# A change to a kernel

A Trainium2 kernel in raw Bass. Each change is traced through the code before it is run; then its result is given, and at the end why.

## The inputs

The reference program's inputs, by name, type and shape:

~~~text
x: float32 [8, 1024, 256]
adj: float32 [8, 1024, 1024]
L0_gnn_W: float32 [256, 512]
L1_gnn_Wv: float32 [256, 256]
L1_gnn_bv: float32 [256]
L1_gnn_aw: float32 [512, 1]
L1_gnn_ab: float32 [1]
L1_gnn_Wk: float32 [3, 256, 256]
L1_gnn_bk: float32 [3, 256]
L2_gnn_W1: float32 [256, 256]
L2_gnn_b1: float32 [256]
L2_gnn_W2: float32 [256, 256]
L2_gnn_b2: float32 [256]
L2_gnn_W3: float32 [256, 256]
L2_gnn_b3: float32 [256]
L3_gnn_Wq: float32 [256, 256]
L3_gnn_bq: float32 [256]
L3_gnn_Wk: float32 [256, 256]
L3_gnn_bk: float32 [256]
L3_gnn_Wv: float32 [256, 256]
L3_gnn_bv: float32 [256]
L3_gnn_Wo: float32 [256, 256]
L3_gnn_bo: float32 [256]
~~~

## The kernel

This version passes the check below. Parts that the changes do not touch are left out, as marked.

~~~python
from contextlib import ExitStack
import concourse.bass as bass
from concourse import mybir
F32 = mybir.dt.float32
F32R = mybir.dt.float32r
ALU = mybir.AluOpType
ACT = mybir.ActivationFunctionType
AX = mybir.AxisListType
P = 128
def build_program(nc: bass.Bass, d: dict, out: bass.AP):
    B, N, F = d["x"].shape
    NT = N // P
    FT = F // P
    HALVES = N // 512
    TPH = NT // HALVES
    H = 8
    HD = F // H
    G = P // HD
    UNITS = NT * H
    EPS_DEG, EPS_ROW, EPS_LN = 1e-6, 1e-12, 1e-5
    SLOPE = 0.2
    LAG = 2
    QSCALE = 2.0 * HD ** -0.5
    STACK = 3 * HD
    COPIES = 2 * G * HALVES
    W_L0X, W_L0G, W_K0, W_K1, W_K2, W_G1, W_G2, W_G3, W_Q, W_K, W_V, W_O = range(12)
    BLOCKS = NT // 2
    PAIRS = NT // 2
    x_units = lambda layer, half: [("x", layer, half, ft) for ft in range(FT)]
    halves_of = lambda name, t: [(name, t, half) for half in range(HALVES)]
    adj_units = lambda *js: sum([halves_of("adj", j) for j in js], [])
    TP_L0 = adj_units(0, 1) + x_units(0, 0) + adj_units(2, 3) + x_units(0, 1) + adj_units(4, 5, 6, 7)
    TP_L1 = x_units(1, 0) + x_units(1, 1) + [("al", t) for t in range(NT)]
    TP_ORDER = TP_L0 + TP_L1 + sum([x_units(layer, half) for layer in (2, 3) for half in range(HALVES)], [])
    tp = {unit: n for n, unit in enumerate(TP_ORDER)}
    TP_UNITS = len(TP_ORDER)
    def banks_of(n, unit):
        if n < len(TP_L0):
            return ((4, 5, 2, 3)[n % 4],)
        if unit[0] == "al":
            return ((6, 7), (4, 5))[unit[1] % 2]
        return (4 + n % 2,)
    BANKS = [banks_of(n, unit) for n, unit in enumerate(TP_ORDER)]
    FREED = [max([m + 1 for m in range(n) if set(BANKS[m]) & set(BANKS[n])], default=0) for n in range(TP_UNITS)]
    QK = [(1, 0, 0), (1, 1, 0), (0, 0, 0), (1, 0, 1), (1, 1, 1), (0, 1, 0), (0, 0, 1), (0, 1, 1)]
    PR_ORDER = ([("g", k) for k in range(PAIRS)] + [("layer 0", t) for t in range(NT)] +
                [("sj", 0), ("si", 0), ("v", 0), ("v", 1), ("sj", 1)] + [("v", k) for k in range(2, PAIRS)] + [("si", 1)] +
                [("z", k) for k in range(PAIRS)] + [("h", t) for t in range(NT)] +
                [(f"conv {c}", k) for c in range(3) for k in range(PAIRS)] +
                [("qk", part) for part in QK] + [("values", k) for k in range(PAIRS)])
    pr = {unit: n for n, unit in enumerate(PR_ORDER)}
    PR_UNITS = len(PR_ORDER)
    x_d = d["x"].rearrange("b (t p) f -> b p t f", p=P)
    adj_d = d["adj"].rearrange("b (t p) m -> b t p m", p=P)
    out_d = out.rearrange("b (t p) f -> b t p f", p=P)
    x3_d = nc.dram_tensor("x3_spill", [NT, P, F], F32, kind="Internal").ap()
    t_d = nc.dram_tensor("t_spill", [2, NT, P, N], F32, kind="Internal").ap()
    with ExitStack() as ctx:
        def sb(name, shape, dt=F32, stack=ctx):
            return stack.enter_context(nc.sbuf_tensor(name, shape, dt))
        def sem(name):
            return ctx.enter_context(nc.semaphore(name))
# ... lines 63 to 79 left out
        xn = sb("xn", [P, NT, F])
# ... lines 81 to 112 left out
        ctx.enter_context(nc.sbuf_tensor("t_area", [P, 2 * NT * N], F32))
# ... lines 114 to 127 left out
        ctx.enter_context(nc.sbuf_tensor("u_area", [P, 4 * NT * F], F32))
# ... lines 129 to 137 left out
            qk0_hi = sb("qk0_hi", [P, 2, N], F32R, s)
# ... lines 139 to 141 left out
        ctx.enter_context(nc.sbuf_tensor("r_area", [P, 4 * N], F32))
        ps = ctx.enter_context(nc.psum_tensor("ps", [P, 8, 512], F32))
        ACC, TP, PR = 0, 4, 6
# ... lines 145 to 148 left out
        def p_half(u, half):
            if half == 0:
                return pt_0[:, u % P0SLOTS, :, :]
            k = (u + P1SLOTS - 2) % P1SLOTS
            return pt_1[:, k, :, :] if k < P1SLOTS - 2 else pt_2[:, k - (P1SLOTS - 2), :, :]
# ... lines 154 to 171 left out
        pr_full = sem("pr_full")
        pr_act = sem("pr_act")
        pr_free = sem("pr_free")
# ... lines 175 to 191 left out
        var_ready = sem("var_ready")
        rstd_ready = sem("rstd_ready")
        neg_mean = sem("neg_mean")
        xr_biased = sem("xr_biased")
        shift_ready = sem("shift_ready")
        ln_done = sem("ln_done")
        spilled = sem("spilled")
        qk_hi = sem("qk_hi")
        stacked = [sem(f"stacked{g}") for g in range(G)]
        copies_full = sem("copies_full")
        copies_act = sem("copies_act")
        copies_dve = sem("copies_dve")
        s_full = sem("s_full")
# ... lines 205 to 221 left out
        def tp_bank(n):
            return ps[:, BANKS[n][0], :]
        def nth(b, per, n):
            return b * per + n
        def qk_place(part, staged, kept):
            ft, m, half = part
            return (staged[:, m * N + half * 512:m * N + (half + 1) * 512] if ft == 1 else
                    kept[:, m, half * 512:(half + 1) * 512])
        def copies_place(n):
            h, m, half = n // 4, n // 2 % 2, n % 2
            return (q_stack, k_stack)[m][0:STACK, h, half * 512:(half + 1) * 512]
        def tp_x(layer, half):
            return tp["x", layer, half, 0]
        def tp_a(layer, j):
            return tp["adj", j, 0]
        def al_pair(t):
            first = BANKS[tp["al", t]][0]
            return ps[:, first:first + 2, :].rearrange("p h (j i) -> p (h j) i", i=P)
        AF_L0, AF_P2, AF_C1, AF_C2, AF_C3, AF_PER = 0, NT, 2 * NT, 2 * NT + 4, 2 * NT + 8, 3 * NT + 8
        U_G, U_V, U_Z, U_C, U_PER = 0, 4, 4 + PAIRS, 4 + 2 * PAIRS, 4 + 5 * PAIRS
        LN_PER = 4 * NT
        block = ctx.enter_context(nc.Block())
        @block.sync
        def _(sp):
# ... lines 246 to 264 left out
            for h in range(2):
                sp.dma_start(xn[:, TPH * h:TPH * (h + 1), :], x_d[0, :, TPH * h:TPH * (h + 1), :]).then_inc(x_in[h], 16)
            for t in range(NT):
                sp.dma_start(adjn[:, t, :], adj_d[0, t]).then_inc(adj_in[t], 16)
            def element(b, last):
# ... lines 270 to 275 left out
                    at = slice(2 * k * P, 2 * (k + 1) * P)
                    sp.wait_ge(acc_full, nth(b, AF_PER, AF_P2 + 2 * k + 2))
                    for n, kept in enumerate((t_hi, t_lo)):
                        sp.dma_start(f32(kept[:, :, at]), t_d[n, :, :, at].rearrange("j p n -> p j n")).then_inc(t_in[k], 16)
                for t in range(NT):
                    sp.wait_ge(ln_done, nth(b, LN_PER, 2 * NT + t + 1))
                    sp.dma_start(x3_d[t], xn[:, t, :]).then_inc(spilled, 16)
                for g in range(G):
                    rows = slice(HD * g, HD * (g + 1))
                    for n in range(2):
                        if g == 0:
                            sp.wait_ge(pr_free, nth(b, PR_UNITS, pr["qk", (1, n, 1)] + 1))
                        at = slice(n * N, (n + 1) * N)
                        hi, lo = f32(u_hi[rows, at]), f32(u_lo[rows, at])
                        stack = q_stack if n == 0 else k_stack
                        for part, src in enumerate((hi, hi, lo) if n == 0 else (lo, hi, hi)):
                            sp.dma_start(f32(stack[HD * part:HD * (part + 1), G + g, :]), src).then_inc(stacked[g], 16)
                for g in range(G):
                    sp.wait_ge(stacked[g], nth(b, 16 * 6, 16 * 6))
                for t in range(NT):
                    if t == 0:
                        sp.wait_ge(spilled, nth(b, 16 * NT, 16 * NT))
                    if t >= 2:
                        store(b, t - 2)
                        sp.wait_ge(out_done[t % 2], nth(b, 8 * NT, 16 * (t // 2)))
                    sp.dma_start(xr[:, t % 2, :], x3_d[t]).then_inc(xr_in[t % 2], 16)
                    if not last:
                        sp.wait_ge(masked, nth(b, UNITS, H * (t + 1)))
                        sp.dma_start(adjn[:, t, :], adj_d[b + 1, t]).then_inc(adj_in[t], 16)
                if not last:
                    sp.wait_ge(ctx_done, nth(b, 2 * NT, 2 * NT))
                    for h in range(2):
                        sp.dma_start(xn[:, TPH * h:TPH * (h + 1), :],
                                     x_d[b + 1, :, TPH * h:TPH * (h + 1), :]).then_inc(x_in[h], 16)
                store(b, NT - 2)
                store(b, NT - 1)
# ... lines 312 to 314 left out
            def store(b, t):
                sp.wait_ge(ln_done, nth(b, LN_PER, 3 * NT + t + 1))
                sp.dma_start(out_d[b, t], xr[:, t % 2, :]).then_inc(out_done[t % 2], 16)
# ... lines 318 to 320 left out
        SET_LOADS = 16 * (1 + 1 + 3 + 5 + 2 + 2 + 4 + 4)
# ... lines 322 to 331 left out
            def layer_norm(b, layer):
                for t in range(NT):
                    norm_tile(b, layer, t)
            def norm_tile(b, layer, t):
                k = t % 4
                pool.wait_ge(stat_ready, nth(b, LN_PER, layer * NT + t + 1))
                pool.tensor_tensor(vare[:, k:k + 1], mv[:, k, 1:2], eps_ln[:, :], ALU.add).then_inc(var_ready, 1)
                pool.tensor_tensor(nmean[:, k:k + 1], zero[:, :], mv[:, k, 0:1], ALU.subtract).then_inc(neg_mean, 1)
                pool.wait_ge(var_ready, nth(b, LN_PER, layer * NT + t + 1))
                pool.tensor_tensor(rstd[:, k:k + 1], vare[:, k:k + 1], expo[:, 0:1], ALU.pow).then_inc(rstd_ready, 1)
                pool.wait_ge(neg_mean, nth(b, LN_PER, layer * NT + t + 1))
                pool.wait_ge(rstd_ready, nth(b, LN_PER, layer * NT + t + 1))
                pool.tensor_tensor(shift[:, k:k + 1], nmean[:, k:k + 1], rstd[:, k:k + 1],
                                   ALU.mult).then_inc(shift_ready, 1)
# ... lines 346 to 367 left out
        def _(pe):
            def three(dst, a_hi, a_lo, b_hi, b_lo, first, last, check=False):
                pe.matmul(dst, a_hi, b_hi, start=first, stop=False, skip_group_check=check)
                pe.matmul(dst, a_hi, b_lo, start=False, stop=False, skip_group_check=check)
                return pe.matmul(dst, a_lo, b_hi, start=False, stop=last, skip_group_check=check)
# ... lines 373 to 403 left out
            def tp_wait(b, n):
                if FREED[n]:
                    pe.wait_ge(tp_free, nth(b, TP_UNITS, FREED[n]))
            def transpose_x_half(b, layer, half):
                n = tp_x(layer, half)
                if layer == 0:
                    pe.wait_ge(x_in[half], nth(b, 16, 16))
                else:
                    pe.wait_ge(ln_done, nth(b, LN_PER, (layer - 1) * NT + TPH * (half + 1)))
                for ft in range(FT):
                    tp_wait(b, n)
                    for t in range(TPH):
                        last = pe.transpose(tp_bank(n)[:, t * P:(t + 1) * P],
                                            xn[:, TPH * half + t, ft * P:(ft + 1) * P], ident)
                    last.then_inc(tp_full, 1)
                    n += 1
            def transpose_adj(b, layer, j):
                for half in range(HALVES):
                    n = tp_a(layer, j) + half
                    tp_wait(b, n)
                    for t in range(TPH):
                        i = TPH * half + t
                        if layer == 0 and j == 0:
                            pe.wait_ge(adj_in[i], nth(b, 16, 16))
                        last = pe.transpose(tp_bank(n)[:, t * P:(t + 1) * P],
                                            adjn[:, i, j * P:(j + 1) * P], ident)
                    last.then_inc(tp_full, 1)
            def transpose_alpha(b, t):
                pe.wait_ge(al_ready, nth(b, NT, t + 1))
                if t == 0:
                    pe.wait_ge(pr_free, nth(b, PR_UNITS, pr["si", 1] + 1))
                tp_wait(b, tp["al", t])
                for j in range(NT):
                    last = pe.transpose(al_pair(t)[:, j, :], al(t)[:, j * P:(j + 1) * P], ident)
                last.then_inc(tp_full, 1)
            def project(dst, w, rows, a_hi=xt_hi, a_lo=xt_lo):
                for ft in range(FT):
                    last = three(dst, a_hi[:, ft, rows * P:(rows + 1) * P], a_lo[:, ft, rows * P:(rows + 1) * P],
                                 w_hi[:, w, ft, :], w_lo[:, w, ft, :], ft == 0, ft == FT - 1)
                return last
            def pr_bank(b, n):
                if n >= 2 and PR_ORDER[n - 2][0] == "z":
                    pe.wait_ge(pr_act, nth(b, NT + PAIRS, NT + PR_ORDER[n - 2][1] + 1))
                elif n >= 2 and PR_ORDER[n - 2][0] == "layer 0":
                    pe.wait_ge(pr_act, nth(b, NT + PAIRS, PR_ORDER[n - 2][1] + 1))
                elif n >= 2:
                    pe.wait_ge(pr_free, nth(b, PR_UNITS, n - 1))
                return ps[:, PR + n % 2, :]
            def project_pairs(b, name, w, rows_ready, pairs=range(PAIRS)):
                for k in pairs:
                    pe.wait_ge(*rows_ready(k))
                    dst = pr_bank(b, pr[name, k])
                    for s in range(2):
                        last = project(dst[:, s * F:(s + 1) * F], w, 2 * k + s)
                    last.then_inc(pr_full, 1)
            def rows_wait(b, name, j):
                if j % 2 == 0:
                    if name == "z":
                        pe.wait_ge(u_ready, nth(b, PAIRS, j // 2 + 1))
                    else:
                        pe.wait_ge(pr_free, nth(b, PR_UNITS, pr[name, j // 2] + 1))
            def transposed_product(dst, ft, j, half, first, last):
                return three(dst, uh[:, j, ft * P:(ft + 1) * P], ul[:, j, ft * P:(ft + 1) * P],
                             t_hi[:, j, half * 512:(half + 1) * 512], t_lo[:, j, half * 512:(half + 1) * 512],
                             first, last)
            def repeated(w, ft):
                return w[:, ft, 0:1].broadcast_to([P, P])
            def si_columns(b, half):
                dst = pr_bank(b, pr["si", half])
                for t in range(TPH):
                    rows = slice((TPH * half + t) * P, (TPH * half + t + 1) * P)
                    for ft in range(FT):
                        for part in (xt_hi, xt_lo):
                            last = pe.matmul(dst[:, 2 * t:2 * t + 2], part[:, ft, rows], wsi_pair[:, ft, :],
                                             start=(ft == 0 and part is xt_hi), stop=(ft == FT - 1 and part is xt_lo))
                last.then_inc(pr_full, 1)
            def xt_wait(b, layer):
                return lambda k: (tp_free, nth(b, TP_UNITS, tp_x(layer, k // (PAIRS // 2)) + 2))
            def row_product(b, t, af):
                name, k = {AF_L0: ("g", 0), AF_P2: ("z", NT), AF_C3: ("conv 2", 2 * NT)}[af]
                if t >= 4:
                    pe.wait_ge(acc_free, nth(b, 3 * NT, k + t - 3))
                for j in range(NT):
                    if t == 0:
                        rows_wait(b, name, j)
                    if t == 0 and af == AF_L0:
                        pe.wait_ge(tp_free, nth(b, TP_UNITS, tp_a(0, j) + 2))
                    last = three(ps[:, ACC + t % 4, 0:F], t_hi[:, j, t * P:(t + 1) * P], t_lo[:, j, t * P:(t + 1) * P],
                                 uh[:, j, :], ul[:, j, :], j == 0, j == NT - 1)
                last.then_inc(acc_full, 1)
            def stack_copies(b, n):
                h, m, half = n // 4, n // 2 % 2, n % 2
                if n >= 4:
                    pe.wait_ge(copies_dve if n % 2 else copies_act, nth(b, COPIES // 2, n // 2 - 1))
                at = slice(half * 512, (half + 1) * 512)
                block = lambda k, count: placer[:, (4 * h + k) * HD:(4 * h + k + count) * HD]
                dst = ps[0:STACK, ACC + n % 4, :]
                if m == 0:
                    pe.matmul(dst, block(2, 3), qk0_hi[:, 0, at], start=True, stop=False)
                    last = pe.matmul(dst, block(0, 3), qk0_lo[:, 0, at], start=False, stop=True)
                else:
                    pe.matmul(dst, block(1, 3), qk0_hi[:, 1, at], start=True, stop=False)
                    last = pe.matmul(dst, block(3, 3), qk0_lo[:, 1, at], start=False, stop=True)
                last.then_inc(copies_full, 1)
            def scores(b, u):
                qt, h = divmod(u, H)
                if u == 0:
                    pe.wait_ge(copies_act, nth(b, COPIES // 2, COPIES // 2))
                    pe.wait_ge(copies_dve, nth(b, COPIES // 2, COPIES // 2))
                if G <= u < 2 * G:
                    pe.wait_ge(stacked[u - G], nth(b, 16 * 6, 16 * 6))
                if u >= 2:
                    pe.wait_ge(masked, nth(b, UNITS, u - 1))
                for half in range(HALVES):
                    last = pe.matmul(ps[:, 2 * (u % 2) + half, :], q_stack[0:STACK, h, qt * P:(qt + 1) * P],
                                     k_stack[0:STACK, h, half * 512:(half + 1) * 512], start=True, stop=True)
                last.then_inc(s_full, 1)
            def transpose_p(b, u):
                pe.wait_ge(exp_done, nth(b, UNITS, u + 1))
                for half in range(HALVES):
                    if u >= 1:
                        pe.wait_ge(p_dve if half == 0 else p_act, nth(b, UNITS, u))
                    for t in range(TPH):
                        last = pe.transpose(ps[:, TP + half, t * P:(t + 1) * P],
                                            r[:, u % RSLOTS, (TPH * half + t) * P:(TPH * half + t + 1) * P], ident)
                    last.then_inc(p_full, 1)
            def context(b, grp, part):
                qt, g = divmod(grp, 2)
                if part == 0:
                    pe.wait_ge(p_dve, nth(b, UNITS, G * grp + G))
                    if grp == 0:
                        pe.wait_ge(pr_free, nth(b, PR_UNITS, PR_UNITS))
                    elif g == 0:
                        pe.wait_ge(c_raw, nth(b, NT, qt))
# ... lines 538 to 546 left out
            def spread_denominators(b, qt):
                pe.wait_ge(rp_ready, nth(b, NT, qt + 1))
                if qt >= 1:
                    pe.wait_ge(h_sum, nth(b, NT, qt))
                for g in range(2):
                    for hh in range(G):
                        h = g * G + hh
                        last = pe.matmul(ps[HD * hh:HD * (hh + 1), 7, g * P:(g + 1) * P],
                                         rprow[:, qt % 2, h:h + 1].broadcast_to([P, HD]), ident[:, :],
                                         start=True, stop=True, tile_position=(0, HD * hh))
                last.then_inc(rbc_full, 1)
            def output(b, qt):
                pe.wait_ge(c_ready, nth(b, NT, qt + 1))
                for g in range(2):
                    last = three(ps[:, 7, 0:F], c_hi[:, g, :], c_lo[:, g, :], w_hi[:, W_O, g, :], w_lo[:, W_O, g, :],
                                 g == 0, g == 1)
                last.then_inc(o_full, 1)
            pe.wait_ge(set_act, 12)
            for b in range(B):
# ... lines 566 to 617 left out
                for t in range(NT):
                    project(pr_bank(b, pr["h", t])[:, 0:F], W_K0, t).then_inc(pr_full, 1)
                    row_product(b, t, AF_P2)
                    if t == NT - 3:
                        transpose_x_half(b, 2, 0)
                project_pairs(b, "conv 0", W_G1, xt_wait(b, 2), range(2))
                transpose_x_half(b, 2, 1)
                project_pairs(b, "conv 0", W_G1, xt_wait(b, 2), range(2, PAIRS))
                pe.wait_ge(acc_free, nth(b, 3 * NT, 2 * NT))
                for half in range(HALVES):
                    for k in range(BLOCKS // 2 * half, BLOCKS // 2 * (half + 1)):
                        pe.wait_ge(t_in[k], nth(b, 32, 32))
                    for ft in range(FT):
# ... lines 631 to 634 left out
                        last.then_inc(acc_full, 1)
                h_wait = lambda c: (lambda k: (h_ready, nth(b, 8, 4 * c + (2 if k < NT // 4 else 4))))
                project_pairs(b, "conv 1", W_G2, h_wait(0))
                for half in range(HALVES):
                    for ft in range(FT):
# ... lines 640 to 643 left out
                        last.then_inc(acc_full, 1)
                project_pairs(b, "conv 2", W_G3, h_wait(1))
                for t in range(NT):
                    row_product(b, t, AF_C3)
                    if t == NT - 3:
                        transpose_x_half(b, 3, 0)
                for n, (ft, m, half) in enumerate(QK):
                    if n == 3:
                        transpose_x_half(b, 3, 1)
                    pe.wait_ge(tp_free, nth(b, TP_UNITS, tp_x(3, half) + 2))
                    dst = pr_bank(b, pr["qk", (ft, m, half)])
                    cols_h, w = slice(half * 512, (half + 1) * 512), (W_Q, W_K)[m]
                    for et in range(FT):
                        last = three(dst, w_hi[:, w, et, ft * P:(ft + 1) * P], w_lo[:, w, et, ft * P:(ft + 1) * P],
                                     xt_hi[:, et, cols_h], xt_lo[:, et, cols_h], et == 0, et == FT - 1)
                    last.then_inc(pr_full, 1)
                pe.wait_ge(pr_free, nth(b, PR_UNITS, pr["qk", QK[-1]] + 1))
                for n in range(COPIES):
                    stack_copies(b, n)
                scores(b, 0)
                for s in range(UNITS + 10):
                    if s + 1 < UNITS:
                        scores(b, s + 1)
                    if s < PAIRS:
                        project_pairs(b, "values", W_V, xt_wait(b, 3), range(s, s + 1))
                    if LAG <= s < UNITS + LAG:
                        transpose_p(b, s - LAG)
                    for part in range(2):
                        grp, late = divmod(s - 7 - 2 * part, G)
                        if late == 0 and 0 <= grp < 2 * NT:
                            context(b, grp, part)
                    if s >= 12 and (s - 12) % H == 0 and (s - 12) // H < NT:
# ... lines 676 to 679 left out
        def _(act):
# ... lines 681 to 683 left out
            for n, slot in enumerate((W_L0X, W_L0G, W_Q, W_K, W_V, W_O)):
                act.wait_ge(set_pe, n + 1)
                copy(w_hi[:, slot, :, :].rearrange("p k o -> p (k o)"), ps[:, TP + n % 2, :],
                     QSCALE if slot == W_Q else 1.0).then_inc(set_act, 1)
            copy(w_hi[:, W_K0:W_G3 + 1, :, :].rearrange("p w k o -> p (w k o)"),
                 st_nat[:, :, :, :].rearrange("p w k o -> p (w k o)")).then_inc(set_act, 1)
            copy(ones_2[:, :], ones[:, 0:2])
            for k in range(0, 4 * G * HD, P):
                copy(placer[:, k:k + P], ones[:, :], 0.0)
            copy(placer[:, 4 * G * HD:], ones[:, 0:2 * HD], 0.0).then_inc(set_act, 1)
            act.wait_ge(set_act, 8)
            for h in range(G):
# ... lines 696 to 712 left out
            def x_transposed(b, layer, half):
                for ft in range(FT):
                    n = tp_x(layer, half) + ft
                    act.wait_ge(tp_full, nth(b, TP_UNITS, n + 1))
                    copy(xt_hi[:, ft, half * 512:(half + 1) * 512], tp_bank(n)).then_inc(tp_hi, 1)
            def adj_transposed(b, layer, j):
                for half in range(HALVES):
                    n = tp_a(layer, j) + half
                    act.wait_ge(tp_full, nth(b, TP_UNITS, n + 1))
                    copy(t_hi[:, j, half * 512:(half + 1) * 512], tp_bank(n)).then_inc(tp_hi, 1)
            def rows_from_pr(b, name, pairs=range(PAIRS)):
                for k in pairs:
                    n = pr[name, k]
                    act.wait_ge(pr_full, nth(b, PR_UNITS, n + 1))
                    copy(u_hi[:, k * 512:(k + 1) * 512], ps[:, PR + n % 2, :]).then_inc(u_act, 1)
            def hidden(b, c, af):
                for k in range(2 * FT):
                    n, half, ft = 4 * c + k, k // FT, k % FT
                    act.wait_ge(acc_full, nth(b, AF_PER, af(k)))
                    if n >= 2:
                        act.wait_ge(h_ready, nth(b, 8, n - 1))
                    act.activation(ev[:, n % 2, 0:512], ps[:, ACC + k, :], ACT.Relu,
                                   bias=cols[:, c, ft:ft + 1]).then_inc(h_raw, 1)
                    act.wait_ge(h_raw, nth(b, 8, n + 1))
                    copy(xt_hi[:, ft, half * 512:(half + 1) * 512], ev[:, n % 2, 0:512]).then_inc(h_hi, 1)
            def normalise(b, layer, t):
                act.wait_ge(shift_ready, nth(b, LN_PER, layer * NT + t + 1))
                src, dst = (y[:, t % 4, :], xn[:, t, :]) if layer < 3 else (xr[:, t % 2, :], xr[:, t % 2, :])
                act.activation(dst, src, ACT.Identity, bias=shift[:, t % 4:t % 4 + 1],
                               scale=rstd[:, t % 4:t % 4 + 1]).then_inc(ln_done, 1)
            for b in range(B):
# ... lines 744 to 771 left out
                def scaled(t):
                    if t == TPH:
                        act.wait_ge(si_ready, nth(b, 2, 2))
                    act.activation(al(t), sj_row[:, :], ACT.Identity, bias=si_scaled[:, t:t + 1],
                                   scale=SLOPE).then_inc(e_scaled, 1)
                def exponential(t):
                    act.wait_ge(e_lin, nth(b, NT, t + 1))
                    act.activation(al(t), al(t), ACT.Exp).then_inc(e_exp, 1)
# ... lines 780 to 794 left out
                for k in range(NT // 2 + 1):
                    if k < NT // 2:
                        n = pr["z", k]
                        act.wait_ge(pr_full, nth(b, PR_UNITS, n + 1))
                        if k >= 2:
                            act.wait_ge(pr_free, nth(b, PR_UNITS, pr["z", k - 2] + 1))
                        copy(ev[:, k % 2, 0:512], ps[:, PR + n % 2, :]).then_inc(pr_act, 1)
                    if k >= 1:
                        act.wait_ge(pr_free, nth(b, PR_UNITS, pr["z", k - 1] + 1))
                        copy(u_hi[:, (k - 1) * 512:k * 512], ev[:, (k - 1) % 2, 512:1024]).then_inc(u_act, 1)
                for t in range(NT - 3):
                    normalise(b, 1, t)
# ... lines 807 to 817 left out
                rows_from_pr(b, "conv 2")
                for t in range(NT - 3):
                    normalise(b, 2, t)
                x_transposed(b, 3, 0)
                normalise(b, 2, NT - 3)
                normalise(b, 2, NT - 2)
                for k, part in enumerate(QK):
                    if k == 2:
                        normalise(b, 2, NT - 1)
                    if k == 3:
                        x_transposed(b, 3, 1)
                    ft, m, half = part
                    n = pr["qk", part]
                    act.wait_ge(pr_full, nth(b, PR_UNITS, n + 1))
                    act.activation(qk_place(part, u_hi, qk0_hi), ps[:, PR + n % 2, :], ACT.Identity,
                                   bias=cols[:, 2 + m, ft:ft + 1]).then_inc(qk_hi, 1)
                for n in range(0, COPIES, 2):
                    act.wait_ge(copies_full, nth(b, COPIES, n + 1))
                    copy(copies_place(n), ps[0:STACK, ACC + n % 4, :]).then_inc(copies_act, 1)
                for s in range(UNITS + 14):
                    if s >= 21 and (s - 21) % H == 0 and (s - 21) // H < NT:
                        normalise(b, 3, (s - 21) // H)
                    if LAG <= s < UNITS + LAG:
                        u = s - LAG
                        if u == 0:
# ... lines 843 to 845 left out
                        if u >= P1SLOTS:
                            act.wait_ge(ctx_done, nth(b, 2 * NT, (u - P1SLOTS) // G + 1))
                        copy(p_half(u, 1).rearrange("p t q -> p (t q)"), ps[:, TP + 1, :]).then_inc(p_act, 1)
                    if s < UNITS:
                        qt, h = divmod(s, H)
                        act.wait_ge(neg_max, nth(b, UNITS, s + 1))
                        if h == 0 and qt >= 2:
                            act.wait_ge(rp_ready, nth(b, NT, qt - 1))
                        act.activation(r[:, s % RSLOTS, :], r[:, s % RSLOTS, :], ACT.Exp, bias=nmax[:, s % 4:s % 4 + 1],
                                       accum_out=prow[:, qt % 2, h:h + 1]).then_inc(exp_done, 1)
                    if s >= 13 and (s - 13) % H == 0 and (s - 13) // H < NT:
                        qt = (s - 13) // H
                        act.wait_ge(rbc_full, nth(b, NT, qt + 1))
                        if qt >= 1:
                            act.wait_ge(c_raw, nth(b, NT, qt))
                        copy(rbc[:, :, :].rearrange("p g q -> p (g q)"), ps[:, 7, 0:2 * P]).then_inc(rbc_ready, 1)
                    if s >= 14 and (s - 14) % H == 0 and (s - 14) // H < NT:
                        qt = (s - 14) // H
                        act.wait_ge(c_raw, nth(b, NT, qt + 1))
                        if qt >= 1:
                            act.wait_ge(o_full, nth(b, NT, qt))
                        copy(c_hi[:, :, :], c_f[:, :, :]).then_inc(c_hi_ready, 1)
        @block.vector
        def _(dve):
# ... lines 870 to 877 left out
            dve.wait_ge(set_pe, 7)
            dve.tensor_copy(st_wvt[:, :, :].rearrange("p k o -> p (k o)"), ps[:, TP, :]).then_inc(set_dve, 1)
            dve.memset(st_ab[:, 1:2], 0.0).then_inc(set_dve, 1)
            dve.wait_ge(set_act, 7)
# ... lines 882 to 892 left out
            def alone():
                dve.sem_inc(passed, 1)
            def rest(dst, value, hi, done):
                dve.tensor_tensor(dst, value, f32(hi), ALU.subtract).then_inc(done, 1)
            def x_transposed(b, layer, half):
                for ft in range(FT):
                    n = tp_x(layer, half) + ft
                    at = slice(half * 512, (half + 1) * 512)
                    dve.wait_ge(tp_hi, nth(b, TP_UNITS, n + 1))
                    dve.tensor_tensor(xt_lo[:, ft, at], tp_bank(n), f32(xt_hi[:, ft, at]),
                                      ALU.subtract).then_inc(tp_free, 1)
            def adj_transposed(b, layer, j):
                for half in range(HALVES):
                    n = tp_a(layer, j) + half
                    at = slice(half * 512, (half + 1) * 512)
                    dve.wait_ge(tp_hi, nth(b, TP_UNITS, n + 1))
                    dve.tensor_tensor(t_lo[:, j, at], tp_bank(n), f32(t_hi[:, j, at]),
                                      ALU.subtract).then_inc(tp_free, 1)
            def rows_from_pr(b, name, u0, pairs=range(PAIRS)):
                for k in pairs:
                    n = pr[name, k]
                    at = slice(k * 512, (k + 1) * 512)
                    dve.wait_ge(u_act, nth(b, U_PER, u0 + k + 1))
                    dve.tensor_tensor(u_lo[:, at], ps[:, PR + n % 2, :], f32(u_hi[:, at]),
                                      ALU.subtract).then_inc(pr_free, 1)
            def tile_stats(b, layer, t):
                raw_stats(b, layer, t)
                mean_variance(b, layer, t)
            def raw_stats(b, layer, t):
                src = y[:, t % 4, :] if layer < 3 else xr[:, t % 2, :]
                if layer < 3:
                    dve.wait_ge(y_ready, nth(b, 3 * NT, layer * NT + t + 1))
                else:
                    dve.wait_ge(h_sum, nth(b, NT, t + 1))
                dve.bn_stats(stats[:, t % 4, :], src).then_inc(bn_raw, 1)
            def mean_variance(b, layer, t):
                dve.wait_ge(bn_raw, nth(b, LN_PER, layer * NT + t + 1))
                alone()
                dve.bn_aggr(mv[:, t % 4, :], stats[:, t % 4, :]).then_inc(stat_ready, 1)
            def y_free(b, layer, t):
                if t >= 4:
                    dve.wait_ge(ln_done, nth(b, LN_PER, layer * NT + t - 3))
            def relu_residual(b, layer, t):
                y_free(b, layer, t)
                dve.scalar_tensor_tensor(out=y[:, t % 4, :], in0=ev[:, t % 2, F:2 * F], scalar=0.0, in1=xn[:, t, :],
                                         op0=ALU.max, op1=ALU.add).then_inc(y_ready, 1)
            def si_half(b, half):
                n, rows = pr["si", half], slice(TPH * half, TPH * (half + 1))
                dve.wait_ge(pr_full, nth(b, PR_UNITS, n + 1))
                dve.tensor_reduce(si_col[:, rows], ps[:, PR + n % 2, 0:2 * TPH].rearrange("p (t k) -> p t k", k=2),
                                  AX.X, ALU.add).then_inc(pr_free, 1)
                dve.wait_ge(pr_free, nth(b, PR_UNITS, n + 1))
                dve.tensor_scalar(si_scaled[:, rows], si_col[:, rows], SLOPE, None, ALU.mult).then_inc(si_ready, 1)
            def hidden(b, c):
                for k in range(2 * FT):
                    n, half, ft = 4 * c + k, k // FT, k % FT
                    at = slice(half * 512, (half + 1) * 512)
                    dve.wait_ge(h_hi, nth(b, 8, n + 1))
                    rest(xt_lo[:, ft, at], ev[:, n % 2, 0:512], xt_hi[:, ft, at], h_ready)
            for b in range(B):
# ... lines 953 to 995 left out
                def linear(t):
                    dve.wait_ge(e_scaled, nth(b, NT, t + 1))
                    dve.scalar_tensor_tensor(out=al(t), in0=sj_row[:, :], scalar=si_col[:, t:t + 1], in1=al(t),
                                             op0=ALU.add, op1=ALU.max).then_inc(e_lin, 1)
                def weights(t):
                    dve.wait_ge(e_exp, nth(b, NT, t + 1))
                    alone()
                    dve.tensor_tensor_reduce(out=al(t), in0=al(t), in1=adjn[:, t, :], scale=1.0, scalar=0.0, op0=ALU.mult,
                                             op1=ALU.add, accum_out=rsum[:, t:t + 1]).then_inc(al_ready, 1)
# ... lines 1005 to 1041 left out
                for t in range(NT + 1):
                    if t < NT:
                        n = pr["h", t]
                        dve.wait_ge(pr_full, nth(b, PR_UNITS, n + 1))
                        dve.tensor_tensor(ev[:, t % 2, 0:F], ps[:, PR + n % 2, 0:F], bias_k[:, :],
                                          ALU.add).then_inc(pr_free, 1)
                        dve.wait_ge(pr_free, nth(b, PR_UNITS, n + 1))
                        dve.wait_ge(acc_full, nth(b, AF_PER, AF_P2 + t + 1))
                        dve.scalar_tensor_tensor(out=ev[:, t % 2, F:2 * F], in0=ps[:, ACC + t % 4, 0:F],
# ... lines 1051 to 1064 left out
                for t in range(NT + 1):
                    if t < NT:
# ... lines 1067 to 1069 left out
                        dve.wait_ge(acc_free, nth(b, 3 * NT, 2 * NT + t + 1))
                        y_free(b, 2, t)
                        dve.tensor_tensor(y[:, t % 4, :], ev[:, t % 2, 0:F], xn[:, t, :], ALU.add).then_inc(y_ready, 1)
                        tile_stats(b, 2, t)
                    if t == NT - 3:
                        x_transposed(b, 3, 0)
                for k, part in enumerate(QK):
                    if k == 3:
                        x_transposed(b, 3, 1)
                    ft, m, half = part
                    n = pr["qk", part]
                    dve.wait_ge(qk_hi, nth(b, 8, k + 1))
                    dve.scalar_tensor_tensor(out=qk_place(part, u_lo, qk0_lo), in0=ps[:, PR + n % 2, :],
                                             scalar=cols[:, 2 + m, ft:ft + 1], in1=f32(qk_place(part, u_hi, qk0_hi)),
                                             op0=ALU.add, op1=ALU.subtract).then_inc(pr_free, 1)
                for n in range(1, COPIES, 2):
                    dve.wait_ge(copies_full, nth(b, COPIES, n + 1))
                    dve.tensor_copy(copies_place(n), ps[0:STACK, ACC + n % 4, :]).then_inc(copies_dve, 1)
                for s in range(UNITS + 13):
                    if s < UNITS:
                        qt, h = divmod(s, H)
                        dve.wait_ge(s_full, nth(b, UNITS, s + 1))
                        if s >= RSLOTS:
                            dve.wait_ge(p_full, nth(b, 2 * UNITS, 2 * (s - RSLOTS) + 2))
                        if s >= 4:
                            dve.wait_ge(neg_max, nth(b, UNITS, s - 3))
                        alone()
                        dve.tensor_tensor_reduce(
                            out=r[:, s % RSLOTS, :], in0=ps[:, 2 * (s % 2):2 * (s % 2) + 2, :].rearrange("p a c -> p (a c)"),
                            in1=adjn[:, qt, :], scale=1.0, scalar=-3.0e38, op0=ALU.mult, op1=ALU.max,
                            accum_out=mmax[:, s % 4:s % 4 + 1]).then_inc(masked, 1)
                    if s < PAIRS:
                        n = pr["values", s]
                        if s == 0:
                            dve.wait_ge(spilled, nth(b, 16 * NT, 16 * NT))
                        dve.wait_ge(pr_full, nth(b, PR_UNITS, n + 1))
                        dve.tensor_copy(xn[:, 2 * s:2 * s + 2, :].rearrange("p t f -> p (t f)"),
                                        ps[:, PR + n % 2, :]).then_inc(pr_free, 1)
                    if LAG <= s < UNITS + LAG:
                        u = s - LAG
                        if u == 0:
                            for g in range(G):
                                dve.wait_ge(stacked[g], nth(b, 16 * 6, 16 * 6))
                        dve.wait_ge(p_full, nth(b, 2 * UNITS, 2 * u + 1))
                        if u >= P0SLOTS:
                            dve.wait_ge(ctx_half, nth(b, 2 * NT, (u - P0SLOTS) // G + 1))
                        dve.tensor_copy(p_half(u, 0).rearrange("p t q -> p (t q)"), ps[:, TP, :]).then_inc(p_dve, 1)
                    if s >= 8 and (s - 8) % H == 0 and (s - 8) // H < NT:
                        qt = (s - 8) // H
# ... lines 1119 to 1142 left out
def kernel(**inputs):
# ... lines 1144 to 1149 left out
    for name, value in inputs.items():
        a = np.ascontiguousarray(value)
        arrays[f"in_{name}"] = a
        drams[name] = nc.dram_tensor(f"in_{name}", a.shape, mybir.dt.from_np(a.dtype), kind="ExternalInput").ap()
    shape = arrays["in_x"].shape
    out = nc.dram_tensor("out", shape, F32, kind="ExternalOutput").ap()
# ... lines 1156 to 1159 left out
~~~

## The check

Each version is built for the chip and then run in the instruction-level simulator with its race detector on. The run must end, and the outputs must be finite and agree with the reference within bounds. A version can fail by a data race, a semaphore race, a deadlock, NaN or inf, wrong values, a read of memory that it has not written, or a refusal by the build. The simulator fills memory that was never written with NaN and refuses most reads of bytes that still belong to an earlier tile.

## Change 1, to the kernel above

~~~diff
--- before.py
+++ after.py
@@ -22,7 +22,9 @@
     LAG = 2
     QSCALE = 2.0 * HD ** -0.5
     STACK = 3 * HD
-    COPIES = 2 * G * HALVES
+    COPIES = [(h, 0, 0) for h in range(G)] + [(h, 1, 0) for h in range(G)] + [(h, 1, 1) for h in range(G)] + \
+             [(h, 0, 1) for h in range(G)]
+    EARLY = 3 * G
     W_L0X, W_L0G, W_K0, W_K1, W_K2, W_G1, W_G2, W_G3, W_Q, W_K, W_V, W_O = range(12)
     BLOCKS = NT // 2
     PAIRS = NT // 2
@@ -42,12 +44,13 @@
         return (4 + n % 2,)
     BANKS = [banks_of(n, unit) for n, unit in enumerate(TP_ORDER)]
     FREED = [max([m + 1 for m in range(n) if set(BANKS[m]) & set(BANKS[n])], default=0) for n in range(TP_UNITS)]
-    QK = [(1, 0, 0), (1, 1, 0), (0, 0, 0), (1, 0, 1), (1, 1, 1), (0, 1, 0), (0, 0, 1), (0, 1, 1)]
+    QK = [(1, 0, 0), (1, 1, 0), (0, 0, 0), (0, 1, 0), (1, 0, 1), (1, 1, 1), (0, 1, 1), (0, 0, 1)]
     PR_ORDER = ([("g", k) for k in range(PAIRS)] + [("layer 0", t) for t in range(NT)] +
                 [("sj", 0), ("si", 0), ("v", 0), ("v", 1), ("sj", 1)] + [("v", k) for k in range(2, PAIRS)] + [("si", 1)] +
                 [("z", k) for k in range(PAIRS)] + [("h", t) for t in range(NT)] +
                 [(f"conv {c}", k) for c in range(3) for k in range(PAIRS)] +
-                [("qk", part) for part in QK] + [("values", k) for k in range(PAIRS)])
+                [("qk", part) for part in QK[:4]] + [("values", 0)] + [("qk", part) for part in QK[4:]] +
+                [("values", k) for k in range(1, PAIRS)])
     pr = {unit: n for n, unit in enumerate(PR_ORDER)}
     PR_UNITS = len(PR_ORDER)
     x_d = d["x"].rearrange("b (t p) f -> b p t f", p=P)
@@ -195,7 +198,7 @@
         xr_biased = sem("xr_biased")
         shift_ready = sem("shift_ready")
         ln_done = sem("ln_done")
-        spilled = sem("spilled")
+        spilled = [sem(f"spilled{h}") for h in range(2)]
         qk_hi = sem("qk_hi")
         stacked = [sem(f"stacked{g}") for g in range(G)]
         copies_full = sem("copies_full")
@@ -228,8 +231,14 @@
             return (staged[:, m * N + half * 512:m * N + (half + 1) * 512] if ft == 1 else
                     kept[:, m, half * 512:(half + 1) * 512])
         def copies_place(n):
-            h, m, half = n // 4, n // 2 % 2, n % 2
+            h, m, half = COPIES[n]
             return (q_stack, k_stack)[m][0:STACK, h, half * 512:(half + 1) * 512]
+        def copies_bank(n):
+            return ps[0:STACK, ACC + n % 4 if n < 2 * G else TP + n % 2 if n < EARLY else PR + 1, :]
+        def copies_of(n):
+            on_act = n % 2 == 0 or n >= EARLY
+            count = sum(1 for k in range(n + 1) if (k % 2 == 0 or k >= EARLY) == on_act)
+            return (copies_act, EARLY // 2 + G, count) if on_act else (copies_dve, EARLY // 2, count)
         def tp_x(layer, half):
             return tp["x", layer, half, 0]
         def tp_a(layer, j):
@@ -279,7 +288,7 @@
                         sp.dma_start(f32(kept[:, :, at]), t_d[n, :, :, at].rearrange("j p n -> p j n")).then_inc(t_in[k], 16)
                 for t in range(NT):
                     sp.wait_ge(ln_done, nth(b, LN_PER, 2 * NT + t + 1))
-                    sp.dma_start(x3_d[t], xn[:, t, :]).then_inc(spilled, 16)
+                    sp.dma_start(x3_d[t], xn[:, t, :]).then_inc(spilled[t // TPH], 16)
                 for g in range(G):
                     rows = slice(HD * g, HD * (g + 1))
                     for n in range(2):
@@ -294,7 +303,8 @@
                     sp.wait_ge(stacked[g], nth(b, 16 * 6, 16 * 6))
                 for t in range(NT):
                     if t == 0:
-                        sp.wait_ge(spilled, nth(b, 16 * NT, 16 * NT))
+                        for half in spilled:
+                            sp.wait_ge(half, nth(b, 16 * TPH, 16 * TPH))
                     if t >= 2:
                         store(b, t - 2)
                         sp.wait_ge(out_done[t % 2], nth(b, 8 * NT, 16 * (t // 2)))
@@ -491,13 +501,19 @@
                     last = three(ps[:, ACC + t % 4, 0:F], t_hi[:, j, t * P:(t + 1) * P], t_lo[:, j, t * P:(t + 1) * P],
                                  uh[:, j, :], ul[:, j, :], j == 0, j == NT - 1)
                 last.then_inc(acc_full, 1)
+            def copied(b, n):
+                sem, per, count = copies_of(n)
+                pe.wait_ge(sem, nth(b, per, count))
             def stack_copies(b, n):
-                h, m, half = n // 4, n // 2 % 2, n % 2
-                if n >= 4:
-                    pe.wait_ge(copies_dve if n % 2 else copies_act, nth(b, COPIES // 2, n // 2 - 1))
+                h, m, half = COPIES[n]
+                pe.wait_ge(pr_free, nth(b, PR_UNITS, pr["qk", (0, m, half)] + 1))
+                if n >= EARLY:
+                    pe.wait_ge(pr_free, nth(b, PR_UNITS, PR_UNITS))
+                if 4 <= n < 2 * G or 2 * G + 2 <= n < EARLY or n > EARLY:
+                    copied(b, n - (4 if n < 2 * G else 2 if n < EARLY else 1))
                 at = slice(half * 512, (half + 1) * 512)
                 block = lambda k, count: placer[:, (4 * h + k) * HD:(4 * h + k + count) * HD]
-                dst = ps[0:STACK, ACC + n % 4, :]
+                dst = copies_bank(n)
                 if m == 0:
                     pe.matmul(dst, block(2, 3), qk0_hi[:, 0, at], start=True, stop=False)
                     last = pe.matmul(dst, block(0, 3), qk0_lo[:, 0, at], start=False, stop=True)
@@ -508,8 +524,12 @@
             def scores(b, u):
                 qt, h = divmod(u, H)
                 if u == 0:
-                    pe.wait_ge(copies_act, nth(b, COPIES // 2, COPIES // 2))
-                    pe.wait_ge(copies_dve, nth(b, COPIES // 2, COPIES // 2))
+                    copied(b, 2 * G - 2)
+                    copied(b, 2 * G - 1)
+                if u < G:
+                    copied(b, 2 * G + u)
+                if u == H * (NT // 2):
+                    copied(b, len(COPIES) - 1)
                 if G <= u < 2 * G:
                     pe.wait_ge(stacked[u - G], nth(b, 16 * 6, 16 * 6))
                 if u >= 2:
@@ -648,8 +668,12 @@
                     if t == NT - 3:
                         transpose_x_half(b, 3, 0)
                 for n, (ft, m, half) in enumerate(QK):
-                    if n == 3:
+                    if n == 4:
                         transpose_x_half(b, 3, 1)
+                        project_pairs(b, "values", W_V, xt_wait(b, 3), range(1))
+                    if n == 7:
+                        for k in range(G):
+                            stack_copies(b, k)
                     pe.wait_ge(tp_free, nth(b, TP_UNITS, tp_x(3, half) + 2))
                     dst = pr_bank(b, pr["qk", (ft, m, half)])
                     cols_h, w = slice(half * 512, (half + 1) * 512), (W_Q, W_K)[m]
@@ -657,15 +681,19 @@
                         last = three(dst, w_hi[:, w, et, ft * P:(ft + 1) * P], w_lo[:, w, et, ft * P:(ft + 1) * P],
                                      xt_hi[:, et, cols_h], xt_lo[:, et, cols_h], et == 0, et == FT - 1)
                     last.then_inc(pr_full, 1)
-                pe.wait_ge(pr_free, nth(b, PR_UNITS, pr["qk", QK[-1]] + 1))
-                for n in range(COPIES):
+                for n in range(G, 2 * G + 2):
                     stack_copies(b, n)
                 scores(b, 0)
                 for s in range(UNITS + 10):
                     if s + 1 < UNITS:
                         scores(b, s + 1)
-                    if s < PAIRS:
+                    if s == 0:
+                        for n in range(2 * G + 2, EARLY):
+                            stack_copies(b, n)
+                    if 1 <= s < PAIRS:
                         project_pairs(b, "values", W_V, xt_wait(b, 3), range(s, s + 1))
+                    if PAIRS <= s < PAIRS + G:
+                        stack_copies(b, EARLY + s - PAIRS)
                     if LAG <= s < UNITS + LAG:
                         transpose_p(b, s - LAG)
                     for part in range(2):
@@ -821,19 +849,23 @@
                 x_transposed(b, 3, 0)
                 normalise(b, 2, NT - 3)
                 normalise(b, 2, NT - 2)
+                def stacks_copied(ns):
+                    for n in ns:
+                        act.wait_ge(copies_full, nth(b, len(COPIES), n + 1))
+                        copy(copies_place(n), copies_bank(n)).then_inc(copies_act, 1)
                 for k, part in enumerate(QK):
                     if k == 2:
                         normalise(b, 2, NT - 1)
-                    if k == 3:
+                    if k == 4:
                         x_transposed(b, 3, 1)
+                    if k == 7:
+                        stacks_copied(range(0, G, 2))
                     ft, m, half = part
                     n = pr["qk", part]
                     act.wait_ge(pr_full, nth(b, PR_UNITS, n + 1))
                     act.activation(qk_place(part, u_hi, qk0_hi), ps[:, PR + n % 2, :], ACT.Identity,
                                    bias=cols[:, 2 + m, ft:ft + 1]).then_inc(qk_hi, 1)
-                for n in range(0, COPIES, 2):
-                    act.wait_ge(copies_full, nth(b, COPIES, n + 1))
-                    copy(copies_place(n), ps[0:STACK, ACC + n % 4, :]).then_inc(copies_act, 1)
+                stacks_copied(range(G, EARLY, 2))
                 for s in range(UNITS + 14):
                     if s >= 21 and (s - 21) % H == 0 and (s - 21) // H < NT:
                         normalise(b, 3, (s - 21) // H)
@@ -853,6 +885,8 @@
                             act.wait_ge(rp_ready, nth(b, NT, qt - 1))
                         act.activation(r[:, s % RSLOTS, :], r[:, s % RSLOTS, :], ACT.Exp, bias=nmax[:, s % 4:s % 4 + 1],
                                        accum_out=prow[:, qt % 2, h:h + 1]).then_inc(exp_done, 1)
+                    if PAIRS <= s < PAIRS + G:
+                        stacks_copied([EARLY + s - PAIRS])
                     if s >= 13 and (s - 13) % H == 0 and (s - 13) // H < NT:
                         qt = (s - 13) // H
                         act.wait_ge(rbc_full, nth(b, NT, qt + 1))
@@ -1073,18 +1107,30 @@
                         tile_stats(b, 2, t)
                     if t == NT - 3:
                         x_transposed(b, 3, 0)
+                def stacks_copied(ns):
+                    for n in ns:
+                        dve.wait_ge(copies_full, nth(b, len(COPIES), n + 1))
+                        dve.tensor_copy(copies_place(n), copies_bank(n)).then_inc(copies_dve, 1)
+                def values(k):
+                    n = pr["values", k]
+                    if k % 2 == 0:
+                        dve.wait_ge(spilled[k // 2], nth(b, 16 * TPH, 16 * TPH))
+                    dve.wait_ge(pr_full, nth(b, PR_UNITS, n + 1))
+                    dve.tensor_copy(xn[:, 2 * k:2 * k + 2, :].rearrange("p t f -> p (t f)"),
+                                    ps[:, PR + n % 2, :]).then_inc(pr_free, 1)
                 for k, part in enumerate(QK):
-                    if k == 3:
+                    if k == 4:
                         x_transposed(b, 3, 1)
+                        values(0)
+                    if k == 7:
+                        stacks_copied(range(1, G, 2))
                     ft, m, half = part
                     n = pr["qk", part]
                     dve.wait_ge(qk_hi, nth(b, 8, k + 1))
                     dve.scalar_tensor_tensor(out=qk_place(part, u_lo, qk0_lo), in0=ps[:, PR + n % 2, :],
                                              scalar=cols[:, 2 + m, ft:ft + 1], in1=f32(qk_place(part, u_hi, qk0_hi)),
                                              op0=ALU.add, op1=ALU.subtract).then_inc(pr_free, 1)
-                for n in range(1, COPIES, 2):
-                    dve.wait_ge(copies_full, nth(b, COPIES, n + 1))
-                    dve.tensor_copy(copies_place(n), ps[0:STACK, ACC + n % 4, :]).then_inc(copies_dve, 1)
+                stacks_copied(range(G + 1, 2 * G + 2, 2))
                 for s in range(UNITS + 13):
                     if s < UNITS:
                         qt, h = divmod(s, H)
@@ -1098,13 +1144,10 @@
                             out=r[:, s % RSLOTS, :], in0=ps[:, 2 * (s % 2):2 * (s % 2) + 2, :].rearrange("p a c -> p (a c)"),
                             in1=adjn[:, qt, :], scale=1.0, scalar=-3.0e38, op0=ALU.mult, op1=ALU.max,
                             accum_out=mmax[:, s % 4:s % 4 + 1]).then_inc(masked, 1)
-                    if s < PAIRS:
-                        n = pr["values", s]
-                        if s == 0:
-                            dve.wait_ge(spilled, nth(b, 16 * NT, 16 * NT))
-                        dve.wait_ge(pr_full, nth(b, PR_UNITS, n + 1))
-                        dve.tensor_copy(xn[:, 2 * s:2 * s + 2, :].rearrange("p t f -> p (t f)"),
-                                        ps[:, PR + n % 2, :]).then_inc(pr_free, 1)
+                    if s == 0:
+                        stacks_copied(range(2 * G + 3, EARLY, 2))
+                    if 1 <= s < PAIRS:
+                        values(s)
                     if LAG <= s < UNITS + LAG:
                         u = s - LAG
                         if u == 0:
~~~

### Trace

1. Hunks in order.
 - `COPIES` becomes a list of (h, m, half), and `EARLY = 3 * G` is new.
 - `QK` is reordered, and `("values", 0)` moves between the fourth and fifth qk units of `PR_ORDER` (PSUM banks 6 and 7, `pr_full`, `pr_free`).
 - `spilled` becomes two semaphores.
 - `copies_place` is re-keyed, and `copies_bank` and `copies_of` are new (banks 0-3, 4-5, 7; `copies_act`, `copies_dve`).
 - sp increments and waits on the two `spilled` semaphores.
 - PE: `stack_copies` gets new waits; `scores` gets per-head waits; four copies move before the last qk, two to s = 0, and four to s = PAIRS to PAIRS+G-1.
 - ACT: `stacks_copied` in three places.
 - DVE: `stacks_copied` and `values(k)`, with `values(0)` inside the QK loop.

2. Sizes. `tp_bank(n)[:, t * P...]` over 512 columns gives TPH = 4. A qk or pair unit of 512 columns is 2F, so F = 256. `QK` has two halves, so N = 1024, NT = 8, HD = 32, G = 4, PAIRS = 4, UNITS = 64. Copies 0-3 are (h,0,0), 4-7 are (h,1,0), 8-11 are (h,1,1), 12-15 are (h,0,1); EARLY = 12.

3. PR numbering. Before qk there are 4+8+8+4+8+12 = 44 units. The qk units are 44-47, values 0 is 48, the other qk units are 49-52, values 1-3 are 53-55, and PR_UNITS is 56. DVE increments `pr_free` for k = 0..3, then `values(0)`, then k = 4..7, then values 1..3, which is the same order. PE's unit 48 waits `pr_free` for 47, meaning units up to 46, which DVE frees before `x_transposed(b, 3, 1)`. Unit 52 takes bank 6 and unit 53 takes bank 7. No cycle arises here.

4. Does `values(0)` overwrite `xn` too early? It writes tiles 0 and 1. `spilled[0]` at 64 means tiles 0-3 have left. The PE transposes of both halves precede `tp_hi`, on which DVE waited in `x_transposed(b, 3, 1)`. `values(1)` needs tiles 2, 3, covered by the same wait; `values(2)` waits `spilled[1]`. The DMA page of the Trainium skill accepts only the full count as completion, and both waits ask for all four DMAs. sp waits for both before loading `x3_d`. Sound.

5. Counts in `copies_of`. ACT's copies are 0,2,4,6,8,10,12,13,14,15, ten in all, and the period is EARLY//2+G = 10. DVE's are 1,3,...,11, six in all, with period 6. Both queues make them in that order. `copies_full` is per 16 in both consumers. These agree.

6. PSUM banks. Copies 4-7 reuse banks 0-3 after `copied(n - 4)`. `scores(0)` writes banks 0, 1 after `copied(6)` and `copied(7)`, which by queue count include 4 and 5. `scores(1)` writes banks 2, 3 after the same waits. Copies 8, 9 use banks 4, 5; 10 and 11 follow `copied(8)` and `copied(9)`. `transpose_p(0)` at s = 2 comes after `scores(3)` with its `copied(b, 11)`, while `scores(2)` had `copied(b, 10)`. Copies 12-15 use bank 7 after `pr_free` 56, each later one after `copied(n - 1)`. `spread_denominators` in bank 7 starts at s = 12 at the earliest, behind ACT's later `exp_done`. No bank conflict is found.

7. Do the engines block each other? ACT's copies 0, 2 at k = 7 wait for `copies_full` 1 and 3, issued by PE at n = 7 after qk unit 47 is freed. ACT's copy 10 precedes its first exp, and PE issues it at s = 0 after `scores(1)`. That needs only `copied(9)`, and DVE makes copy 9 before its s loop. DVE's copy 11 follows unit 0's mask, which needs `s_full` 1. All progress.

8. Are the sources of the late copies still alive? At s = 4..7 PE reads `qk0_hi[:, 0, at]` and `qk0_lo[:, 0, at]` with `at` = 512..1023. `qk0_hi` is allocated on the temporary stack `s`, and `r_area` of `[P, 4 * N]` follows it. `qk0_hi` is 2N per partition, and a matching `qk0_lo` makes exactly 4N, so both overlay `r_area`. The lines that place `qk0_lo` and `r` (139 to 141, 129 to 137) are left out, so where `r` lies must be inferred.

9. Inference from space, in units of N fp32 = 4 KiB. `t_area` is 16, `u_area` 8, `r_area` 4, `xn` 2, `adjn` 8. `w_hi` and `w_lo` at 12 slots x 2 x 256 are 6 each. The sum is 50 units = 200 KiB, against about 208 KiB usable by the Trainium skill's SBUF page. `r` with LAG = 2 needs about three or four rows of N (12-16 KiB), which does not fit outside the areas. In attention `q_stack` and `k_stack`, eight heads of N each, take 16N, the size of `t_area`; the `pt` slots need the `u_area`. `r` therefore belongs in `r_area`, as its name says. The former kernel fits this too: every stack copy was finished (`copies_act` and `copies_dve` full) before `scores(0)`, so before any write of `r`.

10. Trace with that overlay, `r` slot 0 = `qk0_hi[:, 0]`, slot 1 = `qk0_hi[:, 1]`, slot 2 = `qk0_lo[:, 0]`. Copies 10 and 11 read m = 1. DVE's unit 0 writes slot 0, and its unit 1 comes after `stacks_copied` of 11, so that pair is ordered. Copies 12-15 are different. DVE units 0 to 3 write `out=r[:, s % RSLOTS, :]` at s = 0..3. PE at s = 4 first passes `scores(5)`, which waits `masked` 4, so those four writes are already done when copy 12 reads q's half 1. The values in slot 0 are then masked scores.

11. Is the overlap also unordered? At copy 12 PE has waited `exp_done` only up to unit 1 (`transpose_p(1)` at s = 3). ACT's exp of unit 2 rewrites slot 2 (`qk0_lo[:, 0, :]`, with RSLOTS at least 3), and DVE's unit 4, whose `s_full` was raised at s = 3, writes slot 0 under RSLOTS = 4 (slot 1 under 3). The waits printed for DVE's unit 4 are `s_full`, `p_full` and `neg_max`; none is on `copies_full` past 12. Neither write is ordered with the matmul's read. For other slot orders, three adjacent rows out of four still include one of m = 0's rows, and copies 12-15 span units up to 7, so unordered pairs remain.

12. Weighing. Numbering, counts, banks and spill waits hold. The late copies read `qk0` after the score rows have begun to reuse its bytes, with nothing ordering some of ACT's and DVE's writes of `r` against PE's reads. Wrong values in q's second half would follow as well, but the race detector should meet the unordered accesses first, at s = 4. The remaining doubt is the unseen placement of `r`. Forecast: a data race.

Verdict before the run: it fails with a data race (chance of passing: 13 in 100).

### Result

The version read memory that it had not written, or went out of bounds.

~~~text
RuntimeError: Attempt to read data for sbuf tensor qk0_hi (id: 71) accessed memory that's potentially conflicting with
  - r (line 63, 
~~~

## Why change 1 failed

Another version passed the same check. Against the failing version (the hunks that bear on the fault; 2 others are left out):

~~~diff
--- before.py
+++ after.py
@@ -22,9 +22,7 @@
     LAG = 2
     QSCALE = 2.0 * HD ** -0.5
     STACK = 3 * HD
-    COPIES = [(h, 0, 0) for h in range(G)] + [(h, 1, 0) for h in range(G)] + [(h, 1, 1) for h in range(G)] + \
-             [(h, 0, 1) for h in range(G)]
-    EARLY = 3 * G
+    COPIES = [(h, m, half) for half in range(HALVES) for m in range(2) for h in range(G)]
     W_L0X, W_L0G, W_K0, W_K1, W_K2, W_G1, W_G2, W_G3, W_Q, W_K, W_V, W_O = range(12)
     BLOCKS = NT // 2
     PAIRS = NT // 2
@@ -502,15 +496,12 @@
                                  uh[:, j, :], ul[:, j, :], j == 0, j == NT - 1)
                 last.then_inc(acc_full, 1)
             def copied(b, n):
-                sem, per, count = copies_of(n)
-                pe.wait_ge(sem, nth(b, per, count))
+                pe.wait_ge(copies_dve if n % 2 else copies_act, nth(b, 2 * G, n // 2 + 1))
             def stack_copies(b, n):
                 h, m, half = COPIES[n]
                 pe.wait_ge(pr_free, nth(b, PR_UNITS, pr["qk", (0, m, half)] + 1))
-                if n >= EARLY:
-                    pe.wait_ge(pr_free, nth(b, PR_UNITS, PR_UNITS))
-                if 4 <= n < 2 * G or 2 * G + 2 <= n < EARLY or n > EARLY:
-                    copied(b, n - (4 if n < 2 * G else 2 if n < EARLY else 1))
+                if 4 <= n < 3 * G or n >= 3 * G + 2:
+                    copied(b, n - (4 if n < 3 * G else 2))
                 at = slice(half * 512, (half + 1) * 512)
                 block = lambda k, count: placer[:, (4 * h + k) * HD:(4 * h + k + count) * HD]
                 dst = copies_bank(n)
@@ -524,12 +515,10 @@
             def scores(b, u):
                 qt, h = divmod(u, H)
                 if u == 0:
-                    copied(b, 2 * G - 2)
-                    copied(b, 2 * G - 1)
+                    copied(b, 3 * G - 2)
+                    copied(b, 3 * G - 1)
                 if u < G:
-                    copied(b, 2 * G + u)
-                if u == H * (NT // 2):
-                    copied(b, len(COPIES) - 1)
+                    copied(b, 3 * G + u)
                 if G <= u < 2 * G:
                     pe.wait_ge(stacked[u - G], nth(b, 16 * 6, 16 * 6))
                 if u >= 2:
@@ -681,19 +670,17 @@
                         last = three(dst, w_hi[:, w, et, ft * P:(ft + 1) * P], w_lo[:, w, et, ft * P:(ft + 1) * P],
                                      xt_hi[:, et, cols_h], xt_lo[:, et, cols_h], et == 0, et == FT - 1)
                     last.then_inc(pr_full, 1)
-                for n in range(G, 2 * G + 2):
+                for n in range(G, 3 * G + 2):
                     stack_copies(b, n)
                 scores(b, 0)
                 for s in range(UNITS + 10):
                     if s + 1 < UNITS:
                         scores(b, s + 1)
                     if s == 0:
-                        for n in range(2 * G + 2, EARLY):
+                        for n in range(3 * G + 2, 4 * G):
                             stack_copies(b, n)
                     if 1 <= s < PAIRS:
                         project_pairs(b, "values", W_V, xt_wait(b, 3), range(s, s + 1))
-                    if PAIRS <= s < PAIRS + G:
-                        stack_copies(b, EARLY + s - PAIRS)
                     if LAG <= s < UNITS + LAG:
                         transpose_p(b, s - LAG)
                     for part in range(2):
@@ -865,7 +852,7 @@
                     act.wait_ge(pr_full, nth(b, PR_UNITS, n + 1))
                     act.activation(qk_place(part, u_hi, qk0_hi), ps[:, PR + n % 2, :], ACT.Identity,
                                    bias=cols[:, 2 + m, ft:ft + 1]).then_inc(qk_hi, 1)
-                stacks_copied(range(G, EARLY, 2))
+                stacks_copied(range(G, 4 * G, 2))
                 for s in range(UNITS + 14):
                     if s >= 21 and (s - 21) % H == 0 and (s - 21) // H < NT:
                         normalise(b, 3, (s - 21) // H)
@@ -885,8 +872,6 @@
                             act.wait_ge(rp_ready, nth(b, NT, qt - 1))
                         act.activation(r[:, s % RSLOTS, :], r[:, s % RSLOTS, :], ACT.Exp, bias=nmax[:, s % 4:s % 4 + 1],
                                        accum_out=prow[:, qt % 2, h:h + 1]).then_inc(exp_done, 1)
-                    if PAIRS <= s < PAIRS + G:
-                        stacks_copied([EARLY + s - PAIRS])
                     if s >= 13 and (s - 13) % H == 0 and (s - 13) // H < NT:
                         qt = (s - 13) // H
                         act.wait_ge(rbc_full, nth(b, NT, qt + 1))
@@ -1130,7 +1115,7 @@
                     dve.scalar_tensor_tensor(out=qk_place(part, u_lo, qk0_lo), in0=ps[:, PR + n % 2, :],
                                              scalar=cols[:, 2 + m, ft:ft + 1], in1=f32(qk_place(part, u_hi, qk0_hi)),
                                              op0=ALU.add, op1=ALU.subtract).then_inc(pr_free, 1)
-                stacks_copied(range(G + 1, 2 * G + 2, 2))
+                stacks_copied(range(G + 1, 3 * G + 2, 2))
                 for s in range(UNITS + 13):
                     if s < UNITS:
                         qt, h = divmod(s, H)
@@ -1145,7 +1130,7 @@
                             in1=adjn[:, qt, :], scale=1.0, scalar=-3.0e38, op0=ALU.mult, op1=ALU.max,
                             accum_out=mmax[:, s % 4:s % 4 + 1]).then_inc(masked, 1)
                     if s == 0:
-                        stacks_copied(range(2 * G + 3, EARLY, 2))
+                        stacks_copied(range(3 * G + 3, 4 * G, 2))
                     if 1 <= s < PAIRS:
                         values(s)
                     if LAG <= s < UNITS + LAG:
~~~

The late copies cause the message. `COPIES` puts the four (h, 0, 1) entries last, and PE issues them by `stack_copies(b, EARLY + s - PAIRS)` at s = 4 to 7. The first matmul of each reads `qk0_hi[:, 0, at]`.

By s = 4 PE has passed `scores(5)`, whose wait `masked` >= 4 means that DVE has finished writing `r` for units 0 to 3. The message says that `qk0_hi` and `r` conflict. So those bytes belong to `r`, and the read is refused. The message does not name the instruction; copy 12 is likely the first.

The deciding rule is the checker's: most reads of bytes that another tensor has since taken are refused, and so is this matmul's. The message shows it.

In the kernel before the change, `scores(b, 0)` waited for all of `copies_act` and `copies_dve`.

The repair reorders `COPIES`, so that 8 to 11 are the last q copies. `scores(0)` waits for `copied(b, 3 * G - 2)` and `copied(b, 3 * G - 1)`. Only k copies 14 and 15 remain at s = 0, and they read row 1. DVE makes copy 15 before mask 1, so of the writes of `r` only those of unit 0, its mask and its exp, can overlap them. That is a cure, given that `r` slot 0 lies clear of row 1, which is not printed.

A chip would be harmed (not run): values of `r`, exponentials or masked scores, would enter the second half of `q_stack` for heads 0 to 3, if the slots lie as inferred.

The trace in hindsight. Step 12 went wrong, not the search. Steps 8 to 10 reached the cause, but step 12 said "the race detector should meet the unordered accesses first".

It assumed without checking that a race outranks the ownership refusal. Step 10 had already shown that `scores(5)` waits for `masked` 4, so DVE's writes of `r` for units 0 to 3 are ordered before copy 12. That ordered overwrite is met on every schedule, and the check's own text says that the simulator "refuses most reads of bytes that still belong to an earlier tile". Step 10 should have ended at that refusal instead of at masked scores in slot 0.

The unordered pair of step 11 with the exp of unit 2 follows from the printed waits if the slots lie as inferred, but the run reported no race. The passing version has no copies at s = 4 to 7, so it lacks that pair.

The sums in step 9 recount correctly. Its placement of `r` was an inference, and the message confirms only the overlap with `qk0_hi`.

To carry over. When a change moves reads of a buffer later than a wait that guarded the reuse of its bytes, find the first write by the new owner. If that write is already ordered before the read, and no unordered write of the same bytes has begun by then, forecast the checker's refusal of the read ahead of a data race.
